# A change to a kernel

A Trainium2 kernel in raw Bass. Each change is traced through the code before it is run; then its result is given, and at the end why.

## The inputs

From the reference program:

~~~python
kernel_name = 'mk_prb_d1_jaxref_r8_855086'
_drawn_inputs = setup_inputs
def setup_inputs(seed: int=0):
    np.random.seed(seed)
    _w = jnp.asarray
    def _L0_attn_setup():
        import jax, jax.numpy as jnp
        import numpy as np
        DIM = 128
        NUM_HEADS = 16
        key = jax.random.key(seed)
        k_x, k_qw, k_qb, k_pw, k_pb = jax.random.split(key, 5)
        x = jax.random.normal(k_x, (2, 256, DIM), dtype=jnp.float32)
        s = 1.0 / np.sqrt(DIM)
        qkv_w = jax.random.uniform(k_qw, (3 * DIM, DIM), minval=-s, maxval=s, dtype=jnp.float32)
        qkv_b = jax.random.uniform(k_qb, (3 * DIM,), minval=-s, maxval=s, dtype=jnp.float32)
        proj_w = jax.random.uniform(k_pw, (DIM, DIM), minval=-s, maxval=s, dtype=jnp.float32)
        proj_b = jax.random.uniform(k_pb, (DIM,), minval=-s, maxval=s, dtype=jnp.float32)
        return {'x': x, 'qkv_w': qkv_w, 'qkv_b': qkv_b, 'proj_w': proj_w, 'proj_b': proj_b}
    _L0_attn_in = _L0_attn_setup()
    def _L0_ffn_setup():
        import jax, jax.numpy as jnp
        import numpy as np
        B, T, D, H, E, TOPK = (2, 256, 128, 512, 8, 2)
        def sq_relu(x):
            return jnp.square(jax.nn.relu(x))
        key = jax.random.key(seed)
        ks = jax.random.split(key, 6)
        s = 0.02
        return {'x': jax.random.normal(ks[0], (B, T, D), dtype=jnp.float32), 'W_router': jax.random.normal(ks[1], (D, E), dtype=jnp.float32) * s, 'W_up': jax.random.normal(ks[2], (E, D, H), dtype=jnp.float32) * s, 'W_down': jax.random.normal(ks[3], (E, H, D), dtype=jnp.float32) * s, 'W_sh_up': jax.random.normal(ks[4], (D, H), dtype=jnp.float32) * s, 'W_sh_down': jax.random.normal(ks[5], (H, D), dtype=jnp.float32) * s}
    _L0_ffn_in = _L0_ffn_setup()
    _d = {'L0_attn_x': _L0_attn_in['x'], 'L0_attn_qkv_w': _L0_attn_in['qkv_w'], 'L0_attn_qkv_b': _L0_attn_in['qkv_b'], 'L0_attn_proj_w': _L0_attn_in['proj_w'], 'L0_attn_proj_b': _L0_attn_in['proj_b'], 'L0_ffn_W_router': _L0_ffn_in['W_router'], 'L0_ffn_W_up': _L0_ffn_in['W_up'], 'L0_ffn_W_down': _L0_ffn_in['W_down'], 'L0_ffn_W_sh_up': _L0_ffn_in['W_sh_up'], 'L0_ffn_W_sh_down': _L0_ffn_in['W_sh_down']}
    _x0 = _d['L0_attn_x']
    _d['L0_attn_x'] = jax.random.normal(jax.random.fold_in(jax.random.key(seed), 1), (16, 256, 128), dtype=_x0.dtype)
    del _x0
    return _d
def setup_inputs(seed=0):
    import zlib
    import numpy as np
    out = dict(_drawn_inputs(seed))
    spreads = {}
    factors = {'L0_ffn_W_router': 3.229, 'L0_ffn_W_up': 3.105, 'L0_ffn_W_down': 2.84}
    for name, (base, spread) in spreads.items():
        noise = np.random.default_rng([zlib.crc32(name.encode()), seed]).standard_normal(out[name].shape)
        drawn = base * np.exp(spread * noise) if base else spread * noise
        out[name] = jnp.asarray(drawn.astype(out[name].dtype))
    for name, factor in factors.items():
        out[name] = (out[name] * factor).astype(out[name].dtype)
    return out
~~~

## The kernel

This version passes the check below. Parts that the changes do not touch are left out, as marked.

~~~python
from contextlib import ExitStack
import concourse.bass as bass
from concourse import mybir
F32 = mybir.dt.float32
F32R = mybir.dt.float32r
I32 = mybir.dt.int32
ALU = mybir.AluOpType
ACT = mybir.ActivationFunctionType
AX_X = mybir.AxisListType.X
P = 128
B, T, D = 16, 256, 128
NH, HD = 16, 8
QUADS, LANES = 4, 4
TT = T // P
TILES = B * TT
E, H = 8, 512
# ... lines 17 to 24 left out
CHUNKS = TILES // CHUNK
# ... lines 26 to 29 left out
PAIRS = TILES + E - 1
NT = 2 * PAIRS
LATE = FFNS - 4
ROUTED_AT = 8
# ... lines 34 to 37 left out
PROJECT = {(c - 2, 1) if c < 3 else (c - 3, 3): c for c in range(B)}
# ... lines 39 to 41 left out
GATHER = [(b, j) for b in range(ROUTED_AT + 1, B) for j in (0, 1, 2, 3, 3, 4, 5, 6, 7)]
# ... lines 43 to 46 left out
def build(nc, x, wqkvT, bqkv, wprojT, bproj, w_router, w_up, w_down, w_sup, w_sdown, slots, results, out):
    with ExitStack() as ctx:
        def sb(name, shape, dt=F32):
            return ctx.enter_context(nc.sbuf_tensor(name, shape, dt))
# ... lines 51 to 54 left out
        X = sb("X", [P, TILES, D])
        xT_hi = sb("xT_hi", [P, B * T], F32R)
        xT_lo = sb("xT_lo", [P, B * T], F32R)
# ... lines 58 to 73 left out
        stats = sb("stats", [P, TILES, 6])
        mean_var = sb("mean_var", [P, TILES, 2])
        norms = sb("norms", [P, 4, TILES])
        chosen_rows = sb("chosen_rows", [P, 4, TILES])
        rank = sb("rank", [P, E])
        tile_counts = sb("tile_counts", [P, 6, E])
        tile_starts = sb("tile_starts", [P, TILES])
        block_index = sb("block_index", [1, PAIRS])
        block_expert = sb("block_expert", [1, PAIRS])
        block_up = sb("block_up", [1, PAIRS], I32)
        block_down = sb("block_down", [1, PAIRS], I32)
        place_of = sb("place_of", [P, 2, TILES], I32)
        pair_hi = sb("pair_hi", [P, 2, P], F32R)
        pair_lo = sb("pair_lo", [P, 2, P], F32R)
# ... lines 88 to 95 stand in the diff
        k_bands = sb("k_bands", [P, BANDS, QUADS, T], F32R)
        v_ones = sb("v_ones", [P, 2, TT, NH * VW])
        probs = sb("probs", [P, 4, 1024])
        maxes = sb("maxes", [P, 2, TT, LANES, 2])
        max_rows = sb("max_rows", [8, 2, T], F32R)
        out_raw = sb("out_raw", [P, 2, T])
        recips = sb("recips", [P, 2, 2 * TT * LANES])
        attn = sb("attn", [P, TT, D])
        attn_T = sb("attn_T", [P, T])
        relu_T = sb("relu_T", [P, 2 * T])
        relu_T1 = sb("relu_T1", [P, 2 * T])
# ... lines 107 to 113 stand in the diff
              for a in (gathered[:, 1].rearrange("p a d -> p (a d)"), relu_T[:]) for k in range(2)]
        hr = probs[:, 0:2].rearrange("p r (c m) -> p r c m", c=HC)
        ys = gathered[:, 0]
        def v_home(c):
            w = TT * (E + D)
            if c < 7:
                a = block_w[:].rearrange("p r h -> p (r h)")[:, c * w:c * w + w]
            elif c < 10:
                a = block_relu[:].rearrange("p r h -> p (r h)")[:, (c - 7) * w:(c - 6) * w]
            else:
# ... lines 124 to 130 stand in the diff
            return down_w[:, LATE:].rearrange("p e c d -> p (e c d)")[:, k * w:k * w + w].rearrange("p (t e) -> p t e", e=E)
        sbank = bank("sbank", 2)
        tbank = bank("tbank", 2)
        obank = bank("obank")
        pbank = bank("pbank")
        wbank = bank("wbank")
        fbank = bank("fbank")
        s_half = [sbank[:, 512 * k:512 * k + 512] for k in range(2)]
# ... lines 139 to 173 left out
        selectors_ready = sem("selectors_ready")
        same_ready = sem("same_ready")
        later_ready = sem("later_ready")
        tile_sums_done = sem("tile_sums_done")
        tile_sums_kept = sem("tile_sums_kept")
        counts_kept = sem("counts_kept")
        chosen_ready = sem("chosen_ready")
# ... lines 181 to 192 left out
        result_ready = sem("result_ready")
# ... lines 194 to 201 left out
        qk_lo_ready = sem("qk_lo_ready")
# ... lines 203 to 210 left out
        batch_added = sem("batch_added")
# ... lines 212 to 228 left out
        def wait(eng, s, n):
            if n > 0:
                eng.wait_ge(s, n)
        def has_end(b):
            return 1 <= b <= B
        def has_values(b):
            return 0 <= b < B
        def has_maxima(b):
            return -1 <= b < B - 1
        def has_projections(b):
            return b < B - 2
        ITERATIONS = range(-2, B + 1)
        def steps(step, eng):
            for p in (-1, 0, 1, 2):
                step(p, 0, p)
            rounds = (PAIRS - 4) // 4
# ... lines 245 to 247 left out
            for p in range(3 + 4 * rounds, PAIRS + 1):
                step(p, 0, p)
        def has(p):
            return not isinstance(p, int) or 0 <= p < PAIRS
        block = ctx.enter_context(nc.Block())
        @block.sync
        def _(sp):
            xv = x.rearrange("b (t p) d -> p (b t) d", p=P)
            ov = out.rearrange("b (t p) d -> p (b t) d", p=P)
            def tokens(k, t0, t1):
                sp.dma_start(X[:, t0:t1, :], xv[:, t0:t1, :]).then_inc(tokens_loaded[k], 16)
            tokens(0, 0, 4)
            for k, (dst, src) in enumerate(((wst[:], wqkvT), (rows[0:1, 0:384], bqkv), (rows[0:1, 384:512], bproj),
                                            (wrouter[:], w_router))):
                sp.dma_start(dst, src).then_inc(weights_loaded[k], 16)
            tokens(1, 4, 12)
            tokens(2, 12, 20)
            sp.dma_start(rawsh, w_sup).then_inc(shared_up_loaded, 16)
            tokens(3, 20, 26)
            tokens(4, 26, 32)
            sp.dma_start(down_w[:, 0], w_sdown.rearrange("(c p) d -> p c d", p=P)).then_inc(shared_down_loaded, 16)
            rows_of = wprojT.rearrange("(n g q d) c -> n q g d c", n=2, g=2, q=LANES)
            for n in range(2):
                for q in range(LANES):
                    for g in range(2):
                        to = 64 * n + 16 * q + HD * g
                        sp.dma_start(wproj[to:to + HD], rows_of[n, q, g]).then_inc(weights_loaded[4], 16)
            sp.wait_ge(bands_set, 2)
            def residual(b):
                sp.dma_start(resid[:, b % 2, :].rearrange("p (t d) -> p t d", t=TT),
                             xv[:, b * TT:b * TT + TT, :]).then_inc(resid_loaded[b % 2], 16)
            def place(c, dst, src, part):
                sp.dma_start(dst[part::4, c % BANDS, :, :].bitcast(F32), src.bitcast(F32)).then_inc(bands_placed[c % 2], 16)
            def bands(c):
                r = c % 2
                sp.wait_ge(qk_hi_ready, 2 * c + 2)
                if c == 1:
                    sp.wait_ge(slots_zeroed, 32)
                wait(sp, scores_T_done, (c - BANDS + 1) * SLOTS)
# ... lines 287 to 290 left out
                sp.wait_ge(qk_lo_ready, c + 1)
                place(c, q_bands, part_lo[:, r, 0, :], 1)
                place(c, k_bands, part_lo[:, r, 1, :], 2)
            def maxima(c, n):
                sp.wait_ge(max_rows_ready, 2 * c + n + 1)
                sp.dma_start(q_bands[TOP::32, c % BANDS, 2 * n:2 * n + 2, :].bitcast(F32),
                             max_rows[:, n, :].bitcast(F32)).then_inc(maxes_placed[n], 16)
            def store(c):
                sp.wait_ge(batch_final, c + 1)
                sp.dma_start(ov[:, c * TT:c * TT + TT, :], X[:, c * TT:c * TT + TT, :]).then_inc(stored, 16)
            def body(b):
                if has_values(b):
                    maxima(b, 1)
                if has_projections(b):
# ... lines 305 to 312 stand in the diff
            row = sp.alloc_register("expert_row")
            up_rows = w_up.rearrange("e p h -> (e p) h")
            def load_w(q, slot):
                sp.reg_load(row, block_up[0:1, bass.ds(q, 1)])
                sp.dma_start(block_w[:, slot, :], up_rows[bass.ds(sp.snap(row, min_val=0, max_val=(E - 1) * P), P), :]
                             ).then_inc(block_w_loaded[slot], 16)
            def routed():
                sp.wait_ge(scattered[0], 16 * TILES)
                sp.wait_ge(scattered[1], 16 * TILES)
                def load(q, slot):
                    rows_ = slots[bass.ds(q * 2 * P, 2 * P), :].rearrange("(k p) d -> p k d", p=P)
                    sp.dma_start(xs[slot], rows_).then_inc(pair_loaded[slot], 16)
                def load_next(q, slot):
                    sp.wait_ge(pair_turned, q + 1)
                    load(q + 4, slot)
                    sp.wait_ge(block_lo_ready, q + 1)
                    load_w(q + 4, slot)
                def store_result(q, r):
                    sp.wait_ge(result_ready, q + 1)
                    rows_ = results[bass.ds(q * 2 * P, 2 * P), :].rearrange("(k p) d -> p k d", p=P)
                    sp.dma_start(rows_, ys[:, 2 * r:2 * r + 2, :]).then_inc(result_stored[r], 16)
                for q in range(4):
# ... lines 335 to 340 stand in the diff
                with sp.Fori(0, rounds) as i:
                    for c in range(2, 6):
                        load_next(i * 4 + c, c % 4)
                        store_result(i * 4 + (c - 2), c % 2)
                for q in range(2 + 4 * rounds, PAIRS - 4):
                    load_next(q, q % 4)
                    store_result(q - 2, q % 2)
                for q in range(PAIRS - 6, PAIRS):
                    store_result(q, q % 2)
            for b in ITERATIONS:
                body(b)
                if b in (1, 2, 4, 5):
                    if b == 4:
                        sp.wait_ge(places_ready, 2)
                    for e in {1: range(2), 2: range(2, 4), 4: range(4, 6), 5: range(6, 8)}[b]:
                        sp.dma_start(down_w[:, e + 1], w_down[e].rearrange("(c p) d -> p c d", p=P)).then_inc(down_loaded, 16)
                if b == 6:
                    sp.wait_ge(v_ready, 7)
                    for q in range(4):
                        load_w(q, q)
                if b == ROUTED_AT:
                    routed()
            for c in range(len(FINAL), B):
                store(c)
            sp.wait_ge(stored, 16 * B)
        @block.gpsimd
        def _(pool):
            nc.gpsimd.memset(ident[:], 0.0).then_inc(ident_ready, 1)
            pool.wait_ge(ident_ready, 1)
            nc.gpsimd.affine_select(out=ident[:], in_=ident[:], compare_op=ALU.not_equal, fill=1.0, base=0,
                                    pattern=[[-1, P]], channel_multiplier=1).then_inc(ident_ready, 1)
            nc.gpsimd.memset(k_bands[:].bitcast(F32), 1.0).then_inc(bands_set, 1)
            nc.gpsimd.memset(v_ones[:], 0.0).then_inc(v_ones_set, 1)
# ... lines 374 to 382 stand in the diff
                nc.gpsimd.iota(block_index[:], pattern=[[1, PAIRS]], base=0, channel_multiplier=0,
                               allow_small_or_imprecise_dtypes=True).then_inc(selectors_ready, 1)
            def add_bias(b):
                pool.wait_ge(resid_loaded[b % 2], 16 * (b // 2 + 1))
                x2 = resid[:, b % 2, :].rearrange("p (t d) -> p t d", t=TT)
                nc.gpsimd.tensor_tensor(x2, x2, bias_rows[:, D:].unsqueeze(1).to_broadcast([P, TT, D]),
                                        ALU.add).then_inc(resid_biased, 1)
            def after_scores(b, j):
# ... lines 391 to 399 left out
            def collect(n):
# ... lines 401 to 403 left out
                pool.indirect_dma_start(
                    out=gathered[:, c % RING, k * TT + t, :], out_offset=None, in_=results,
                    in_offset=bass.IndirectOffsetOnAxis(ap=place_of[:, k, c * TT + t:c * TT + t + 1], axis=0),
                ).then_inc(rows_gathered[c % RING], 16)
            def split(src):
                nc.gpsimd.tensor_copy(up_hi[:], src).then_inc(up_hi_ready, 1)
                pool.wait_ge(up_hi_ready, 1)
                nc.gpsimd.tensor_tensor(up_lo[:], src, up_hi[:].bitcast(F32), ALU.subtract).then_inc(up_lo_ready, 1)
            selectors()
            pool.wait_ge(same_ready, 1)
            for h in range(2):
# ... lines 415 to 422 stand in the diff
            for c in range(CHUNKS - POOLED, CHUNKS):
                for t in range(CHUNK * c, CHUNK * c + CHUNK):
                    ins = nc.gpsimd.tensor_scalar(X[:, t, :], X[:, t, :], mean_var[:, t, 0:1], norms[:, 1, t:t + 1],
                                                  ALU.subtract, ALU.mult)
                ins.then_inc(pooled_ready, 1)
            links = [0]
            def link(ins):
                links[0] += 1
                ins.then_inc(pool_link, 1)
                pool.wait_ge(pool_link, links[0])
            def place():
                spot, work, halves, spots = table(0), table(3), table(4), chosen_rows[:, 2, :].unsqueeze(2)
                pool.wait_ge(expert_starts_ready, 1)
                link(nc.gpsimd.tensor_tensor(spot, table(6), tile_counts[:, 4, :].unsqueeze(1).to_broadcast([P, TILES, E]), ALU.add))
                for k in range(2):
                    link(nc.gpsimd.tensor_tensor(work, spot, table(1 + k), ALU.mult))
                    link(nc.gpsimd.tensor_tensor(halves[:, :, 0:4], work[:, :, 0:4], work[:, :, 4:8], ALU.add))
                    link(nc.gpsimd.tensor_tensor(halves[:, :, 4:6], halves[:, :, 0:2], halves[:, :, 2:4], ALU.add))
                    link(nc.gpsimd.tensor_tensor(spots, halves[:, :, 4:5], halves[:, :, 5:6], ALU.add))
                    nc.gpsimd.tensor_copy(place_of[:, k, :], chosen_rows[:, 2, :]).then_inc(places_ready, 1)
                    pool.wait_ge(places_ready, k + 1)
            def hidden0(c):
                pool.wait_ge(relu_ready, 2 * c + 1)
                wait(pool, batch_projected, c)
                nc.gpsimd.tensor_tensor(hidden_T[:, 0:2, :].rearrange("p c m -> p (c m)"), relu_T[:], relu_T[:],
                                        ALU.mult).then_inc(hidden0_ready, 1)
            def keep_values(c):
                pool.wait_ge(v_kept, c + 1)
                wait(pool, values_done, (c - 1) * QUADS)
                nc.gpsimd.tensor_tensor(
# ... lines 453 to 455 left out
                    ALU.add).then_inc(v_ready, 1)
# ... lines 457 to 460 left out
            for b in range(B):
# ... lines 462 to 466 left out
                if b == ROUTED_AT + 1:
                    for r in range(2):
                        pool.wait_ge(result_stored[r], 16 * ((PAIRS + 1 - r) // 2))
                for j in range(SLOTS):
                    if j == 2 and b + 1 < B:
# ... lines 472 to 476 left out
                    for k in range(SHARE[j]):
                        if FIRST <= (b, j) < (ROUTED_AT + 1, 0) and sent < 2 * TILES:
# ... lines 479 to 482 left out
                    if b > ROUTED_AT:
# ... lines 484 to 487 left out
            for n in range(fetched, 4 * B):
                collect(n)
        @block.scalar
        def _(act):
            def high_part(c):
                act.wait_ge(chunk_turned, c + 1)
                nc.scalar.activation(xT_hi[:, 512 * c:512 * c + 512], t_half[c % 2], ACT.Copy).then_inc(xT_hi_ready, 1)
# ... lines 495 to 502 left out
            def prepare(c):
# ... lines 504 to 508 left out
                if c == 3:
                    roots(3, 3 * CHUNK, TILES)
# ... lines 511 to 523 left out
                    act.dma_start(dst[:, 0:4 * some].rearrange("p (n w) -> p n w", w=some),
                                  src.unsqueeze(1).to_broadcast([P, 4, some])).then_inc(slots_zeroed, 16)
                    act.dma_start(dst[:, 4 * some:], src[:, 0:all_ - 4 * some]).then_inc(slots_zeroed, 16)
            def routing(b, j):
                if (b, j) == (0, 2):
                    act.wait_ge(v_kept, B)
                    for c0, c1, a in ((0, 7, block_w), (7, 10, block_relu), (10, B, v_late)):
                        n = (c1 - c0) * TT
                        a = a[:].rearrange("p r h -> p (r h)")[:, 0:n * (E + D)].rearrange("p (t w) -> p t w", t=n)
# ... lines 533 to 539 stand in the diff
            def keep_route(c):
                for h, b in enumerate((fbank, obank)):
                    act.wait_ge(logits_ready, 2 * c + h + 1)
                    nc.scalar.activation(v_home(2 * c + h), b[:].rearrange("p (t w) -> p t w", t=TT)[:, :, 0:E + D],
                                         ACT.Copy).then_inc(v_kept, 1)
            def high_qk(c, qk):
                act.wait_ge(qk_projected, c + 1)
                wait(act, bands_placed[c % 2], 96 * (c // 2))
                nc.scalar.activation(part_hi[:, c % 2, qk, :], pbank[:, qk * T:qk * T + T], ACT.Identity,
                                     bias=bias[:, qk:qk + 1]).then_inc(qk_hi_ready, 1)
            def keep_output(c, n):
                act.wait_ge(values_done, c * QUADS + 2 * n + 2)
                wait(act, out_turned, 2 * (c - 1) + n + 1)
                nc.scalar.activation(out_raw[:, n], obank[:, n * T:n * T + T], ACT.Copy).then_inc(out_kept, 1)
            def keep_maxima(c, n):
                act.wait_ge(maxes_turned, 2 * c + n + 1)
                wait(act, maxes_placed[n], 16 * c)
                a = T * (1 - n)
                nc.scalar.activation(max_rows[:, n, :], wbank[0:8, a:a + T], ACT.Copy).then_inc(max_rows_ready, 1)
            def keep_attn_T(c, with_maxima):
# ... lines 560 to 562 left out
                wait(act, batch_projected, c)
                nc.scalar.activation(attn_T[:], wbank[:, 0:T], ACT.Copy).then_inc(attn_T_ready, 1)
            def relu(c, n):
                act.wait_ge(up_done, 2 * c + n + 1)
                wait(act, (hidden0_ready, hidden1_ready)[n], c)
                nc.scalar.activation((relu_T, relu_T1)[n][:], fbank[:], ACT.Relu).then_inc(relu_ready, 1)
            def last_relu(n):
                act.wait_ge(last_up_done, n + 1)
                nc.scalar.activation(last_hidden[:, 2 * n:2 * n + 2, :].rearrange("p c m -> p (c m)"), s_half[n],
                                     ACT.Relu).then_inc(last_relu_ready, 1)
            def body(b):
                F, A, N, Q = has_end(b), has_values(b), has_maxima(b), has_projections(b)
                for j in range(SLOTS):
                    if A:
                        act.wait_ge(scores_T_done, b * SLOTS + j + 1)
                        wait(act, values_done, b * QUADS + j // 2 - 1)
                        nc.scalar.activation(probs[:, j % 4, :], tbank[:], ACT.Exp, scale=SCALE).then_inc(exps_ready, 1)
                    if j == 0 and A:
                        keep_maxima(b, 1)
                    if j == 1 and F:
                        keep_output(b - 1, 1)
                    if (b, j) in PROJECT and j == 1:
                        for qk in range(2):
# ... lines 586 to 593 stand in the diff
                        relu(b - 1, 1)
                    if j == 5 and A:
                        keep_output(b, 0)
                    if j == 4 and F:
                        keep_attn_T(b - 1, N)
                    if j == 4 and N:
                        keep_maxima(b + 1, 0)
                    if (b, j) in TURN:
# ... lines 602 to 608 left out
            def step(p, i, c):
                if has(p + 1):
                    act.wait_ge(block_w_loaded[(c + 1) % 4], i * 16 + ((c + 1) // 4 + 1) * 16)
                    wait_any(block_up_done, p * 2)
                    nc.scalar.activation(block_hi[:, (c + 1) % 2, :], block_w[:, (c + 1) % 4, :], ACT.Copy).then_inc(block_hi_ready, 1)
                if has(p):
                    for k in range(2):
                        act.wait_ge(block_up_done, p * 2 + (k + 1))
                        wait_any(block_squared, p * 2 + (k - 1))
                        nc.scalar.activation(block_relu[:, k, :], (t_half, (wbank[:], fbank[:]))[c % 2][k], ACT.Relu).then_inc(block_relu_ready, 1)
                if has(p + 1):
                    act.wait_ge(pair_turned, p + 2)
                    nc.scalar.activation(pair_hi[:].rearrange("p k d -> p (k d)"), s_half[0][:, 0:2 * P],
                                         ACT.Copy).then_inc(pair_hi_ready, 1)
                if has(p - 1):
# ... lines 624 to 626 left out
                    nc.scalar.activation(ys[:, 2 * r:2 * r + 2, :].rearrange("p k d -> p (k d)"), pbank[:, 0:2 * D],
                                         ACT.Copy).then_inc(result_ready, 1)
            for b in ITERATIONS:
                body(b)
                after(b)
                if b == ROUTED_AT:
# ... lines 633 to 635 left out
        def _(dve):
# ... lines 637 to 641 left out
            def statistics(t0, t1):
# ... lines 643 to 650 left out
                nc.vector.tensor_scalar(norms[:, 0, t0:t1], mean_var[:, t0:t1, 1], EPS, None, ALU.add).then_inc(variances_ready, 1)
            def inverse_roots(k, t0, t1):
# ... lines 653 to 657 left out
                link(nc.vector.tensor_scalar(w, w, -0.5, 1.5, ALU.mult, ALU.add))
# ... lines 659 to 672 left out
            def prepare(c):
                if c == 1:
# ... lines 675 to 677 left out
                    statistics(3 * CHUNK, TILES)
                else:
                    low_part(c - 1)
                if c == 2:
                    inverse_roots(3, 3 * CHUNK, TILES)
# ... lines 683 to 712 left out
            nc.vector.tensor_reduce(same[:], ident[:].rearrange("p (k e) -> p e k", e=E), AX_X, ALU.add).then_inc(same_ready, 1)
# ... lines 714 to 716 left out
            def bc(ap):
                return ap.unsqueeze(2).to_broadcast([P, TILES, E])
            ends = tile_counts[:, 3, :]
            def choose(j):
                p, work, rest = table(0), table(3), table(4)
                wt = rank[:].unsqueeze(1).to_broadcast([P, TILES, E])
# ... lines 723 to 726 left out
                def first(k):
                    link(nc.vector.tensor_reduce(chosen_rows[:, 2, :], work, AX_X, ALU.max))
                    link(nc.vector.tensor_tensor(table(1 + k), work, bc(chosen_rows[:, 2, :]), ALU.is_equal))
                if j == 0:
# ... lines 731 to 733 left out
                    link(nc.vector.tensor_scalar(p, p, 1.0, None, ALU.add))
                if j == 1:
                    link(nc.vector.reciprocal(p, p))
                if j == 2:
                    best(0, p)
                if j == 3:
                    first(0)
                if j == 4:
                    link(nc.vector.scalar_tensor_tensor(out=rest, in0=table(1), scalar=-2.0, in1=p, op0=ALU.mult, op1=ALU.add))
                if j == 5:
# ... lines 744 to 750 stand in the diff
                    link(nc.vector.tensor_scalar(chosen_rows[:, 2, :], chosen_rows[:, 2, :], 1e-6, None, ALU.add))
                    link(nc.vector.reciprocal(chosen_rows[:, 3, :], chosen_rows[:, 2, :]))
                    for k in range(2):
                        link(nc.vector.tensor_tensor(chosen_rows[:, k, :], chosen_rows[:, k, :], chosen_rows[:, 3, :], ALU.mult))
            def place(j):
                spot = table(0)
                if j == 0:
                    dve.wait_ge(counts_kept, 1)
                    nc.vector.memset(tile_counts[:, 4, :], 0.0)
                    cmp = spot.rearrange("p t e -> p (t e)").rearrange("p (e t) -> p e t", e=E)
                    link(nc.vector.tensor_tensor(cmp, counts[:, TILES * E:].unsqueeze(2).to_broadcast([P, E, TILES]),
                                                 tile_starts[:].unsqueeze(1).to_broadcast([P, E, TILES]), ALU.is_gt))
                    link(nc.vector.tensor_reduce(tile_counts[:, 0, :], cmp, AX_X, ALU.add))
                if j == 1:
                    for c in range(3):
                        step = 1 << c
                        nc.vector.tensor_copy(tile_counts[:, c + 1, 0:step], tile_counts[:, c, 0:step])
                        link(nc.vector.tensor_tensor(tile_counts[:, c + 1, step:], tile_counts[:, c, step:], tile_counts[:, c, 0:E - step], ALU.add))
# ... lines 769 to 772 left out
                if j >= 2:
                    for e in ((0, 1, 2), (3, 4), (5, 6))[j - 2]:
                        link(nc.vector.scalar_tensor_tensor(out=block_expert[:], in0=block_index[:], scalar=ends[0:1, e:e + 1],
                                                            in1=block_expert[:], op0=ALU.is_ge, op1=ALU.add))
                if j == 4:
                    nc.vector.tensor_scalar(block_down[:], block_expert[:], 1.0, float(H), ALU.add, ALU.mult).then_inc(block_expert_ready, 1)
                    nc.vector.tensor_scalar(block_up[:], block_expert[:], float(P), None, ALU.mult).then_inc(block_expert_ready, 1)
            def low_qk(c):
                dve.wait_ge(qk_hi_ready, 2 * c + 2)
                for qk in range(2):
                    ins = nc.vector.scalar_tensor_tensor(
                        out=part_lo[:, c % 2, qk, :], in0=pbank[:, qk * T:qk * T + T], scalar=bias[:, qk:qk + 1],
                        in1=part_hi[:, c % 2, qk, :].bitcast(F32), op0=ALU.add, op1=ALU.subtract)
                ins.then_inc(qk_lo_ready, 1)
            def row_maxima(c, j):
                g, pair = j // 2, j % 2
                dve.wait_ge(scores_done, c * SLOTS + j + 1)
                wait(dve, maxes_turned, 2 * (c - 1) + g // 2 + 1)
# ... lines 791 to 793 left out
            def hidden1(c):
                dve.wait_ge(relu_ready, 2 * c + 2)
                wait(dve, batch_projected, c)
                nc.vector.tensor_tensor(hidden_T[:, 2:4, :].rearrange("p c m -> p (c m)"), relu_T1[:], relu_T1[:],
                                        ALU.mult).then_inc(hidden1_ready, 1)
            def last_squares(n):
                o = last_hidden[:, 2 * n:2 * n + 2, :].rearrange("p c m -> p (c m)")
                dve.wait_ge(last_relu_ready, n + 1)
                nc.vector.tensor_tensor(o, o, o, ALU.mult).then_inc(last_squared, 1)
            def normalise(c, n):
                dve.wait_ge(out_turned, 2 * c + n + 1)
                wait(dve, attn_turned, c)
# ... lines 806 to 815 left out
            def add_batch(c):
# ... lines 817 to 820 left out
                if c < B - 1:
                    nc.vector.tensor_tensor(early[:, c, :] if c < EARLY else Xf[:, c * TT * D:(c + 1) * TT * D], fbank[:, 0:T],
                                            resid[:, c % 2, :], ALU.add).then_inc(batch_added, 1)
                else:
                    nc.vector.tensor_tensor(X[:, c * TT:c * TT + TT, :], sbank[:].rearrange("p (t w) -> p t w", t=TT)[:, :, 0:D],
                                            resid[:, c % 2, :].rearrange("p (t d) -> p t d", t=TT), ALU.add).then_inc(batch_added, 1)
            def first_expert(c):
                dve.wait_ge(batch_added, c + 1)
                dve.wait_ge(rows_gathered[c % RING], (c // RING + 1) * 64)
                for t in range(TT):
                    o = X[:, c * TT + t, :]
                    nc.vector.scalar_tensor_tensor(out=o, in0=gathered[:, c % RING, t, :], scalar=chosen_rows[:, 0, c * TT + t:c * TT + t + 1],
                                                   in1=early[:, c, t * D:t * D + D] if c < EARLY else o, op0=ALU.mult, op1=ALU.add).then_inc(first_expert_added, 1)
            def second_expert(c):
                dve.wait_ge(first_expert_added, (c + 1) * TT)
                for t in range(TT):
                    o = X[:, c * TT + t, :]
                    ins = nc.vector.scalar_tensor_tensor(out=o, in0=gathered[:, c % RING, TT + t, :], scalar=chosen_rows[:, 1, c * TT + t:c * TT + t + 1],
                                                         in1=o, op0=ALU.mult, op1=ALU.add)
                ins.then_inc(batch_final, 1)
            def body(b):
                F, A, N, Q = has_end(b), has_values(b), has_maxima(b), has_projections(b)
                for j in range(SLOTS):
                    if (b, j) in TURN:
                        prepare(TURN[b, j])
                    for k in CHOOSE.get((b, j), ()):
                        choose(k)
                    if (b, j) in PLACE:
                        place(PLACE[b, j])
                    if N:
                        row_maxima(b + 1, j)
                    if (b, j) in FINAL:
                        first_expert(FINAL[b, j])
                    if divmod(b * SLOTS + j - 1, SLOTS) in FINAL:
                        second_expert(FINAL[divmod(b * SLOTS + j - 1, SLOTS)])
                    if j == 2 and Q:
# ... lines 857 to 864 stand in the diff
                        normalise(b, 0)
                    if j == 7 and F:
                        add_batch(b - 1)
            def wait_any(s, n):
                if not isinstance(n, int) or n > 0:
                    dve.wait_ge(s, n)
            def step(p, i, c):
                if has(p + 1):
# ... lines 873 to 887 left out
            for b in ITERATIONS:
# ... lines 889 to 891 left out
                if b == ROUTED_AT:
                    steps(step, dve)
            for c in range(len(FINAL), B):
# ... lines 895 to 897 left out
        def _(pe):
# ... lines 899 to 902 left out
            def transposed(c):
# ... lines 904 to 909 left out
                wait(pe, xT_lo_ready, c - 1)
# ... lines 911 to 913 left out
            def route(c):
                pe.wait_ge(wrouter_split, 1)
                pe.wait_ge(xT_lo_ready, c + 1)
                for h, b in enumerate((fbank, obank)):
                    wait(pe, v_kept, 2 * c + h - 1)
# ... lines 919 to 923 left out
            def fill(n, to=obank):
# ... lines 925 to 927 left out
            fill(11)
            pe.wait_ge(bias_spread, 1)
            for qk in range(2):
                a = 1024 + D * qk
                nc.tensor.matmul(wbank[:, qk:qk + 1], rows[0:1, a:a + D], rows[0:1, 512:513], start=True, stop=True)
            nc.tensor.matmul(wbank[:, 128:384], rows[0:1, 512:640], rows[0:1, 256:512],
                             start=True, stop=True).then_inc(bias_in_bank, 1)
            fill(6)
# ... lines 936 to 957 stand in the diff
                return xT_hi[:, cols], xT_lo[:, cols]
# ... lines 959 to 964 stand in the diff
            def up(c, n):
                if n == 0:
                    wait(pe, batch_added, c)
                    if c == 0:
                        pe.wait_ge(counts_kept, 1)
                else:
                    pe.wait_ge(relu_ready, 2 * c + 1)
                for k in range(2):
                    w = slice((2 * n + k) * P, (2 * n + k + 1) * P)
                    ins = three(fbank[:, k * T:k * T + T], up_hi[:, w], up_lo[:, w], *tokens_T(c))
                ins.then_inc(up_done, 1)
            def down_and_project(c, t):
                pe.wait_ge(hidden0_ready, c + 1)
                pe.wait_ge(hidden1_ready, c + 1)
                o, s = fbank[:, t * D:t * D + D], slice(t * P, t * P + P)
# ... lines 980 to 985 left out
            def last_up(n):
                pe.wait_ge(maxes_ready, B * SLOTS)
                for k in range(2):
                    w = slice((2 * n + k) * P, (2 * n + k + 1) * P)
                    ins = three(s_half[n][:, k * T:k * T + T], up_hi[:, w], up_lo[:, w], *tokens_T(B - 1))
                ins.then_inc(last_up_done, 1)
            def last_down(t):
                pe.wait_ge(last_squared, 2)
                for k in range(HC):
                    nc.tensor.matmul(s_half[t][:, 0:D], last_hidden[:, k, t * P:t * P + P], down_w[:, 0, k, :],
                                     start=k == 0, stop=False)
            def last_project():
                pe.wait_ge(attn_T_ready, B)
# ... lines 999 to 1017 left out
            def values(c, g):
                pe.wait_ge(exps_ready, c * SLOTS + 2 * g + 2)
                if g == 0:
                    pe.wait_ge(v_ready, c + 1)
                    if c == 0:
                        pe.wait_ge(v_kept, B)
                    wait(pe, out_kept, 2 * c)
# ... lines 1025 to 1033 left out
            def scores(b, j):
                N, A = has_maxima(b), has_values(b)
                g, pair = j // 2, j % 2
                r, r1 = b % BANDS, (b + 1) % BANDS
                if N:
                    if j == 0:
                        pe.wait_ge(bands_placed[(b + 1) % 2], 96 * ((b + 1) // 2 + 1))
                    wait(pe, maxes_ready, (b + 1) * SLOTS + j)
                if A:
# ... lines 1043 to 1046 left out
                    wait(pe, exps_ready, b * SLOTS + j)
# ... lines 1048 to 1063 left out
            def body(b):
                F, A, N, Q = has_end(b), has_values(b), has_maxima(b), has_projections(b)
                for j in range(SLOTS):
# ... lines 1067 to 1069 left out
                        pe.wait_ge(up_lo_ready, 1)
                        pe.wait_ge(shared_down_loaded, 16)
                    if N or A:
                        scores(b, j)
                    if j == 0:
                        if A:
                            wait(pe, attn_ready, 2 * b - 1)
                            if b == 0:
                                pe.wait_ge(max_rows_ready, 1)
# ... lines 1079 to 1086 stand in the diff
                        if (b, j) in PROJECT:
                            project(PROJECT[b, j])
                        if b == 1:
                            count()
# ... lines 1091 to 1097 stand in the diff
                                pe.wait_ge(max_rows_ready, 2 * b + 2)
                            else:
                                pe.wait_ge(attn_ready, 2 * b - 1)
                            turn(b - 1, 1)
                        if A:
                            values(b, 0)
                    if j == 3:
# ... lines 1105 to 1111 stand in the diff
                        if F:
                            turn_attn(b - 1)
                        if N:
                            if b == 0:
                                pe.wait_ge(max_rows_ready, 2)
# ... lines 1117 to 1124 stand in the diff
                        last_project()
                    if j == 6 and A:
                        if F:
                            pe.wait_ge(attn_T_ready, b)
                        if N:
                            pe.wait_ge(max_rows_ready, 2 * b + 3)
                        turn(b, 0)
                        values(b, 2)
                    if j == 7 and F and A:
                        down_and_project(b - 1, 1)
                    if (b, j) in FILL:
                        pe.wait_ge(bias_ready, 1)
                        fill(FILL[b, j], wbank)
# ... lines 1138 to 1146 left out
            def step(p, i, c):
                if has(p):
# ... lines 1149 to 1152 left out
                    for m in range(HC):
                        o = (t_half, (wbank[:], fbank[:]))[c % 2][m // 2][:, m % 2 * T:m % 2 * T + T]
# ... lines 1155 to 1163 left out
                if has(p - 1):
                    wait_any(result_ready, p - 1)
                    pe.wait_ge(block_squared, p * 2)
                    at = pe.snap(experts[(c - 1) % 2], min_val=H, max_val=E * H)
                    for k in range(2):
                        for m in range(HC):
                            ins = nc.tensor.matmul(pbank[:, k * D:k * D + D], hr[:, (c - 1) % 2, m, k * P:k * P + P],
                                                   Dnf[:, bass.ds(at + m * D, D)], start=m == 0, stop=m == HC - 1)
                    ins.then_inc(pair_down_done, 1)
                if has(p + 1):
                    pe.reg_load(experts[(c - 1) % 2], block_down[0:1, bass.ds(p + 1, 1)])
            def routed():
                pe.wait_ge(maxes_ready, (ROUTED_AT + 2) * SLOTS)
                pe.wait_ge(exps_ready, (ROUTED_AT + 1) * SLOTS)
                pe.wait_ge(qk_lo_ready, ROUTED_AT + 3)
                pe.wait_ge(attn_ready, 2 * ROUTED_AT + 1)
                pe.wait_ge(max_rows_ready, 2 * ROUTED_AT + 3)
                pe.wait_ge(batch_added, ROUTED_AT)
# ... lines 1182 to 1188 stand in the diff
                    pe.wait_ge(xT_lo_ready, CHUNKS)
                if b == ROUTED_AT:
                    routed()
def kernel(L0_attn_x, L0_attn_qkv_w, L0_attn_qkv_b, L0_attn_proj_w, L0_attn_proj_b, L0_ffn_W_router,
           L0_ffn_W_up, L0_ffn_W_down, L0_ffn_W_sh_up, L0_ffn_W_sh_down):
    import numpy as np
    import concourse.bacc as bacc
    from concourse.bass_utils import run_bass_kernel_spmd
# ... lines 1197 to 1205 left out
    out = nc.dram_tensor("out_0", (B, T, D), F32, kind="ExternalOutput").ap()
# ... lines 1207 to 1210 left out
~~~

## The check

Each version is built for the chip and then run in the instruction-level simulator with its race detector on. The run must end, and the outputs must be finite and agree with the reference within bounds. A version can fail by a data race, a semaphore race, a deadlock, NaN or inf, wrong values, a read of memory that it has not written, or a refusal by the build. The simulator fills memory that was never written with NaN and refuses most reads of bytes that still belong to an earlier tile.

## Change 1, to the kernel above

~~~diff
--- before.py
+++ after.py
@@ -88,8 +88,12 @@
         gathered = sb("gathered", [P, RING, 2 * TT, D])
         resid = sb("resid", [P, 2, TT * D])
         early = sb("early", [P, EARLY, TT * D])
-        later = sb("later", [P, 2, TILES * E])
+        later = sb("later", [P, 2, TILES * E], F32R)
         same = sb("same", [P, E])
+        same_once = sb("same_once", [P, E], F32R)
+        sel = sb("sel", [P, 2, P], F32R)
+        chosen = sb("chosen", [P, TILES, E], F32R)
+        tile_sums = sb("tile_sums", [P, 2, P], F32R)
         part_hi = sb("part_hi", [P, 2, 2, T], F32R)
         part_lo = sb("part_lo", [P, 2, 2, T], F32R)
         q_bands = sb("q_bands", [P, BANDS, QUADS, T], F32R)
@@ -107,7 +111,6 @@
         hidden_T = sb("hidden_T", [P, HC, T])
         v_late = sb("v_late", [P, B - 10, TT * (E + D)])
         rows = probs[0:1].rearrange("p a b -> p (a b)")
-        sel = gathered[:, 0, 0:2, :]
         rawsh = out_raw[:].rearrange("p n t -> p (n t)")
         wst = gathered[:, 1].rearrange("p a d -> p (a d)")[:, 0:3 * D]
         xs = [a.rearrange("p (k d) -> p k d", d=D)[:, 2 * k:2 * k + 2]
@@ -124,7 +127,6 @@
                 a = v_late[:, c - 10, :]
             return a.rearrange("p (t w) -> p t w", t=TT)
         last_hidden = block_w[:].rearrange("p r (c m) -> p (r c) m", m=T)[:, 0:HC]
-        tile_sums = gathered[:, 0, 2:4, :]
         counts = down_w[:, LATE:].rearrange("p e c d -> p (e c d)")[:, 6 * TILES * E:7 * TILES * E + E]
         def table(k):
             w = TILES * E
@@ -305,8 +307,9 @@
                     bands(b + 2)
                 if has_maxima(b):
                     maxima(b + 1, 0)
-                    wait(sp, batch_added, b)
-                    residual(b + 1)
+                    if b != ROUTED_AT:
+                        wait(sp, batch_added, b)
+                        residual(b + 1)
                 for j in range(SLOTS):
                     if (b, j) in FINAL:
                         store(FINAL[b, j])
@@ -335,6 +338,8 @@
                     if q == 2:
                         sp.wait_ge(batch_projected, ROUTED_AT)
                     load(q, q)
+                sp.wait_ge(batch_added, ROUTED_AT)
+                residual(ROUTED_AT + 1)
                 for q in range(2):
                     load_next(q, q)
                 rounds = (PAIRS - 8) // 4
@@ -374,9 +379,9 @@
             pool.wait_ge(v_ones_set, 1)
             nc.gpsimd.memset(v_ones[:].rearrange("p r t (h c) -> p (r t h) c", c=VW)[:, :, ONE:ONE + 1], 1.0).then_inc(v_ones_set, 1)
             def selectors():
-                nc.gpsimd.memset(sel, 1.0).then_inc(selectors_ready, 1)
+                nc.gpsimd.memset(sel[:].bitcast(F32), 1.0).then_inc(selectors_ready, 1)
                 pool.wait_ge(selectors_ready, 1)
-                nc.gpsimd.affine_select(out=sel[:, 0, :], in_=sel[:, 0, :], compare_op=ALU.is_gt, fill=0.0, base=0,
+                nc.gpsimd.affine_select(out=sel[:, 0, :], in_=sel[:, 0, :].bitcast(F32), compare_op=ALU.is_gt, fill=0.0, base=0,
                                         pattern=[[1, P]], channel_multiplier=-1).then_inc(selectors_ready, 1)
                 nc.gpsimd.iota(tile_starts[:], pattern=[[2 * P, TILES]], base=0, channel_multiplier=0,
                                allow_small_or_imprecise_dtypes=True).then_inc(selectors_ready, 1)
@@ -415,8 +420,9 @@
                 nc.gpsimd.tensor_copy(later[:, h, 0:TILES * E].rearrange("p (t e) -> p t e", e=E),
                                       same[:].unsqueeze(1).to_broadcast([P, TILES, E])).then_inc(later_ready, 1)
                 pool.wait_ge(later_ready, 2 * h + 1)
-                nc.gpsimd.affine_select(out=later[:, h, 0:TILES * E], in_=later[:, h, 0:TILES * E], compare_op=ALU.is_gt, fill=0.0,
+                nc.gpsimd.affine_select(out=later[:, h, 0:TILES * E], in_=later[:, h, 0:TILES * E].bitcast(F32), compare_op=ALU.is_gt, fill=0.0,
                                         base=-P * h, pattern=[[1, TILES * E]], channel_multiplier=-1).then_inc(later_ready, 1)
+            nc.gpsimd.tensor_copy(same_once[:], same[:]).then_inc(later_ready, 1)
             pool.wait_ge(shared_up_loaded, 16)
             split(rawsh)
             pool.wait_ge(rstd_ready, 3)
@@ -533,7 +539,7 @@
                         nc.scalar.activation(table(0)[:, c0 * TT:c1 * TT, :], a[:, :, 0:E], ACT.Exp, scale=-1.0).then_inc(exp_logits_ready, 1)
                 if (b, j) == (1, 0):
                     act.wait_ge(tile_sums_done, 1)
-                    nc.scalar.activation(tile_sums.rearrange("p h d -> p (h d)"), fbank[:, 0:2 * P], ACT.Copy).then_inc(tile_sums_kept, 1)
+                    nc.scalar.activation(tile_sums[:].rearrange("p h d -> p (h d)"), fbank[:, 0:2 * P], ACT.Copy).then_inc(tile_sums_kept, 1)
                 if (b, j) == (1, 1):
                     act.wait_ge(counted, 1)
                     nc.scalar.activation(counts, fbank[:, 0:TILES * E + E], ACT.Copy).then_inc(counts_kept, 1)
@@ -586,8 +592,8 @@
                             high_qk(PROJECT[b, j], qk)
                     if j in (5, 6) and (b, 3) in PROJECT:
                         high_qk(PROJECT[b, 3], j - 5)
-                    if j in (0, 1) and b == B - 1:
-                        last_relu(j)
+                    if j in (1, 3) and b == B - 1:
+                        last_relu(j // 2)
                     if j == 2 and F and A:
                         relu(b - 1, 0)
                     if j == 3 and F and A:
@@ -744,7 +750,7 @@
                     best(1, rest)
                 if j == 6:
                     first(1)
-                    nc.vector.tensor_tensor(table(5), table(1), table(2), ALU.add).then_inc(chosen_ready, 1)
+                    nc.vector.tensor_tensor(chosen[:], table(1), table(2), ALU.add).then_inc(chosen_ready, 1)
                 if j == 7:
                     dve.wait_ge(places_ready, 2)
                     link(nc.vector.tensor_tensor(chosen_rows[:, 2, :], chosen_rows[:, 0, :], chosen_rows[:, 1, :], ALU.add))
@@ -857,8 +863,8 @@
                         low_qk(b + 2)
                     if j == 3 and F:
                         normalise(b - 1, 1)
-                    if j in (1, 2) and b == B - 1:
-                        last_squares(j - 1)
+                    if j in (2, 4) and b == B - 1:
+                        last_squares(j // 2 - 1)
                     if j == 4 and F and A:
                         hidden1(b - 1)
                     if j == 6 and A:
@@ -936,22 +942,22 @@
             transposed(0)
             fill(7)
             pe.wait_ge(wqk_split, 1)
-            chosen = table(5).rearrange("p t e -> p (t e)")
+            all_chosen = chosen[:].rearrange("p t e -> p (t e)")
             def sum_tiles():
                 pe.wait_ge(chosen_ready, 1)
                 pe.wait_ge(selectors_ready, 4)
                 for h in range(2):
-                    ins = nc.tensor.matmul(fbank[:, h * P:h * P + P], chosen[:, h * P:h * P + P], sel[:, 1, :], start=True, stop=True)
+                    ins = nc.tensor.matmul(fbank[:, h * P:h * P + P], all_chosen[:, h * P:h * P + P], sel[:, 1, :], start=True, stop=True)
                 ins.then_inc(tile_sums_done, 1)
             def count():
                 pe.wait_ge(tile_sums_kept, 1)
-                pe.wait_ge(later_ready, 4)
+                pe.wait_ge(later_ready, 5)
                 n = TILES * E
-                nc.tensor.matmul(fbank[:, 0:n], sel[:, 0, :], chosen, start=True, stop=False)
+                nc.tensor.matmul(fbank[:, 0:n], sel[:, 0, :], all_chosen, start=True, stop=False)
                 for h in range(2):
                     nc.tensor.matmul(fbank[:, 0:n], tile_sums[:, h, :], later[:, h, 0:n], start=False, stop=h == 1)
                 for h in range(2):
-                    ins = nc.tensor.matmul(fbank[:, n:n + E], tile_sums[:, h, :], same[:], start=h == 0, stop=h == 1)
+                    ins = nc.tensor.matmul(fbank[:, n:n + E], tile_sums[:, h, :], same_once[:], start=h == 0, stop=h == 1)
                 ins.then_inc(counted, 1)
             def tokens_T(c):
                 cols = slice(c * T, c * T + T)
@@ -959,6 +965,8 @@
             def project(c):
                 pe.wait_ge(xT_lo_ready, c // 2 + 1)
                 wait(pe, qk_lo_ready, c)
+                if c == ROUTED_AT + 3:
+                    pe.wait_ge(result_ready, PAIRS)
                 for qk in range(2):
                     ins = three(pbank[:, qk * T:qk * T + T], wqk_hi[:, qk, :], wqk_lo[:, qk, :], *tokens_T(c))
                 ins.then_inc(qk_projected, 1)
@@ -1079,8 +1087,6 @@
                             turn_maxima(b, 1)
                         if F:
                             values(b - 1, 3)
-                        if b == B - 1:
-                            last_up(0)
                         if b == 1:
                             sum_tiles()
                     if j == 1:
@@ -1091,7 +1097,9 @@
                         if F and A:
                             up(b - 1, 0)
                         if b == B - 1:
-                            last_up(1)
+                            last_up(0)
+                    if j in (1, 3) and b == B:
+                        last_down(j // 2)
                     if j == 2:
                         if F:
                             if A:
@@ -1105,7 +1113,7 @@
                         if F and A:
                             up(b - 1, 1)
                         if b == B - 1:
-                            last_down(0)
+                            last_up(1)
                         if (b, j) in PROJECT:
                             project(PROJECT[b, j])
                     if j == 4:
@@ -1117,8 +1125,6 @@
                             turn_maxima(b + 1, 0)
                         if A:
                             values(b, 1)
-                    if j == 4 and b == B - 1:
-                        last_down(1)
                     if j == 5 and F and A:
                         down_and_project(b - 1, 0)
                     if j == 5 and b == B:
@@ -1182,7 +1188,6 @@
                 pe.wait_ge(block_expert_ready, 2)
                 pe.wait_ge(down_loaded, 16 * E)
                 steps(step, pe)
-                pe.wait_ge(result_ready, PAIRS)
             for b in ITERATIONS:
                 body(b)
                 if b == -1:
~~~

### Trace

1. Hunks in order.
 - Buffers: `later` becomes F32R. `same_once`, `sel`, `chosen` and `tile_sums` become tensors of their own. The aliases of `sel` and `tile_sums` in `gathered[:, 0]` go.
 - sync `body`: `residual(9)` leaves iteration 8.
 - sync `routed`: `batch_added` wait and `residual(9)` come after the four loads.
 - `selectors`, `later`: bitcast reads, plus `same_once` copied with a fifth `later_ready`.
 - scalar: `tile_sums[:]`; `last_relu` moves from j 0,1 to j 1,3.
 - vector: `chosen[:]` replaces `table(5)`; `last_squares` moves from j 1,2 to j 2,4.
 - tensor: F32R operands in `sum_tiles` and `count`; `later_ready` 5; `project(11)` waits `result_ready`; `last_up` moves to (15,1) and (15,3); `last_down` moves to (16,1) and (16,3); `routed` loses its last wait.

2. Space. `sel`, `chosen` and `tile_sums` take 1024 bytes each and `same_once` 32, so 3104 bytes per partition are added. BANDS, RING, EARLY and several tensors are left out, so the total cannot be formed.

3. Who writes `sel` before PE reads it? The memset writes both halves through F32 (count 1), the affine_select writes half 0 (2), the two iotas follow (3, 4), and `pe.wait_ge(selectors_ready, 4)` needs all four. `k_bands` likewise gets its ones by a memset through `.bitcast(F32)` and is an F32R tensor. The operands are in SBUF, so GpSimd's lack of a PSUM path does not arise.

4. `later_ready`: h=0 gives copy 1 and select 2; h=1 gives copy 3 and select 4; `same_once` gives 5. The pool waits at 1 and at 3 still need every earlier increment. `pe.wait_ge(later_ready, 5)` needs all five. The source `same` is covered by `pool.wait_ge(same_ready, 1)`.

5. Does each matmul pair its types? `sum_tiles`: `all_chosen` with `sel`. `count`: `sel` with `all_chosen`, `tile_sums` with `later`, `tile_sums` with `same_once`. All are F32R. Does rounding hurt? `chosen`, `sel`, `later` and `same_once` hold 0 or 1, and a tile sum is at most 128, a small integer; the products and the fp32 sums are small integers too. The reduction into `same` stays F32, so no reduction writes F32R.

6. `table(5)` had which other readers? Printed `place` uses tables 0, 1, 2, 3, 4 and 6; the old `chosen` was the only printed reader of 5. `chosen_ready` is attached to the instruction that now writes `chosen`, and `sum_tiles` waits for it. `tile_sums` is written before `tile_sums_kept`, which `count` awaits.

7. `residual(9)`. It overwrites resid[1], last used by batch 7. `add_batch(7)` raises `batch_added` to 8 at vector (8,7), and `sp.wait_ge(batch_added, ROUTED_AT)` still stands in front of the DMA. Can sync now stall there for ever? `batch_added` 8 needs PE's (8,7) work, which comes before PE's `routed`.

8. Could the pool need resid 9 before it sends the last scatter, while sync now awaits `scattered` first? The scatters are sent before (9,0). The calls of `add_bias` are left out; `add_bias(b)` takes batch b, whose sum is taken only at (b+1,7), so nothing printed requires batch 9 inside iteration 8. No printed line closes a cycle.

9. The loads now may precede `batch_added` 8. Loads 0 and 1 go to `gathered[:, 1]`, the old `wst`; both `scattered` waits stand in front, and the places behind the scatters come from counts that PE made long after the weights were split. Loads 2 and 3 go to `relu_T`; `sp.wait_ge(batch_projected, ROUTED_AT)` follows `hidden0(7)`, its last reader. The next writer, `relu(8, 0)`, is at scalar (9,2), after the scalar steps.

10. `project(11)` waits `result_ready` 39 (PAIRS = 32 + 8 - 1). The printed PROJECT formula puts c = 11 at (8,3), before `routed`; that would hang PE, since results come only from `routed`. Can that placement be the real one? `low_qk(11)` runs at vector (9,2) and reads `pbank`, while `routed` overwrites `pbank[:, 0:2D]` between (8,3) and (9,2). PE's `routed` also waits `qk_lo_ready` only to 11, which is batches 0 to 10. Under (8,3) the passing kernel would have destroyed batch 11's projection.

11. Step 10's placement therefore disagrees with a kernel that passes. Batch 11 must be projected after `routed` and before (9,2). The slot (9,1) fits: PE tests PROJECT in its j == 1 block, and scalar has `if (b, j) in PROJECT and j == 1`. Lines 39 to 41, just after the table, are left out. So the new wait falls at the first `pbank` write after the steps, where `result_ready` 39 is reachable.

12. What else did the removed wait cover? PE's final step p = 39 waits `block_squared` 78, so every relu read of `t_half`, `wbank` and `fbank` has finished. `s_half[0]` was read into `pair_hi` and its low part before the last up-projection. `hr` lies in `probs`; scalar's exp of (9,0) comes after scalar's last read of `pbank`, which needs the last down matmul. Only `pbank` was left to guard, and `project(11)` guards it. Scores, `values(8,3)` and turns at (9,0) use other banks.

13. `last_up(0)` at (15,1) waits `maxes_ready` 128; batch 15's maxima are taken in iteration 14, and at b = 15 N is false, so no score goes to `sbank`. Scalar (15,1) does its exp, `keep_output(14,1)`, then `last_relu(0)`; PE (15,1) needs only exp (15,0) and `batch_added` 14. Vector (15,2) squares it, before `normalise(14,1)` at (15,3).

14. PE (15,3): `up(14,1)` needs relu 29 from scalar (15,2), then `last_up(1)`. Scalar (15,3) runs `last_relu(1)` before `relu(14,1)`; both PE producers precede any wait on these. Vector (15,4) squares half 1, then `hidden1(14)`. PE (15,4) needs exp (15,3) and `normalise(14,1)`, both issued earlier than anything that waits on PE (15,4). No cycle.

15. `last_down(0)` at (16,1) and `last_down(1)` at (16,3) wait `last_squared` 2, which follows both relu reads of `sbank`. Each opens a group in its own bank with `start=k == 0`. The Trainium skill's PSUM page says a new first matmul clears its whole bank's bits; the two halves are distinct 2 KiB banks. `last_project()` at (16,5) comes later and continues them. The former groups already stayed open through iteration 16, over the same neighbours. `last_hidden` in `block_w` has no printed later writer.

16. Weighing. No certain fault is found. The riskiest new access is `project(11)` overwriting `pbank` without the old barrier, closed by `pe.wait_ge(result_ready, PAIRS)`. What remains open are the unprinted PROJECT adjustment and `add_bias` position (a hang), and the unknown space margin. A pass is expected.

Verdict before the run: it passes the check (chance of passing: 77 in 100).

### Result

The version deadlocked.

~~~text
DeadlockException: Deadlock detected!
simulate(): machine quiescent with 17 timeline(s) still parked — deadlock:
  Core 0: ACT waits for PE, PE waits for ACT.
  The program has branches, so an instruction said to be still to come may never run.
  Core 0: ACT is stuck at I-1891 (EventSemaphore, just before kernel.py:585): scores_T_done (Sem197) is 68 and must be >= 69. PE I-5522 (Matmult, kernel.py:1066) would add 1, but comes 14 instructions after I-5506, where PE is stuck; 59 more instructions would add to it.
  Core 0: PE is stuck at I-5506 (Matmult, kernel.py:906): result_ready (Sem168) is 0 and must be >= 39. ACT I-1943 (Activation, kernel.py:633) would add 1, but comes 32 instructions after I-1891, where ACT is stuck; 10 more instructions would add to it.
  Core 0: SP is stuck at I-272 (DMACopy, kernel.py:298): max_rows_ready (Sem201) is 18 and must be >= 19. AC
~~~

## Trying a fix

Step 10 named this hang, and step 11 wrongly dismissed it. `scores_T_done` 69 is slot (8,4), so PE stands in (8,3), inside `project(11)`, at `result_ready` 0 >= 39, which needs ACT's later steps. The first projection after `routed` is `project(12)` at (9,3), hence `ROUTED_AT + 4`.

~~~diff
--- before.py
+++ after.py
@@ -966,5 +966,5 @@
                 pe.wait_ge(xT_lo_ready, c // 2 + 1)
                 wait(pe, qk_lo_ready, c)
-                if c == ROUTED_AT + 3:
+                if c == ROUTED_AT + 4:
                     pe.wait_ge(result_ready, PAIRS)
                 for qk in range(2):
~~~

PE can now leave (8,3), so ACT reaches its steps and raises `result_ready` to 39 before `project(12)` waits for it. Scores, value sums and turns at (9,0) stay in other banks. The later residual load and the moved last-batch work have not been reached by the run, and a left-out `add_bias` position could still hang. The batch 11 read of `pbank` at (9,2) is unchanged from the passing kernel. A pass is likelier than not. Chance of passing: 75 in 100.

The patched version passed the check.

The run confirms that the hang is gone and that the moved work passes; no hunk was tested alone, and the patched version was not run on a chip. The patch cures the deadlock and gives up nothing of the change: PE still leaves `routed` without the barrier. By the printed order another place remains to mend: `low_qk(11)` at (9,2) reads `pbank` after the steps have overwritten its first 256 columns.

## Why change 1 failed

A wait that stands in an in-order queue ahead of work which its own producer needs first never ends. This follows from the code: PE and scalar both enter the steps only after `body(8)`. Before the change the same wait stood after `steps(step, pe)`, where scalar needed nothing further from PE.

A chip would hang too: the semaphore logic alone closes the cycle (not run).

The trace in hindsight. Step 10 reached the fault: "that would hang PE, since results come only from `routed`". Step 11 threw it away: "The slot (9,1) fits". It assumed a moved table entry in left-out lines because the kernel passes, instead of keeping the printed formula. Step 12's "`project(11)` guards it" and step 16's "No certain fault is found" rest on that.

The printed `else (c - 3, 3)`, the new `pe.wait_ge(result_ready, PAIRS)` in `project`, and `if b == ROUTED_AT: routed()` after `body(b)` sufficed.

Step 10's objection was real but not a disproof. By the printed order, `low_qk(11)` takes its query half from overwritten columns in the passing kernel, and still does in the patched version. Why the check lets that pass is not shown; likely its bounds are too wide.

To carry over. When a barrier moves from the end of a phase into a call chosen by a schedule table, evaluate the table for that index and check that no work which the semaphore's producer still needs from the waiting queue stands behind that slot. An apparent flaw in a passing kernel does not prove that the table says something else.
